# A change to a kernel

A Trainium2 kernel in Tile for eight cores. Each change is traced through the code before it is run; then its result is given, and at the end why.

## The inputs

From the reference program:

~~~python
kernel_name = 'mk_conv_seq_d2_conv_nchw256_r2_99af2b'
~~~

The reference program's inputs, by name, type and shape, before any split over the cores:

~~~text
x: bfloat16 [16, 128, 32, 32]
L0_conv_conv_w: bfloat16 [128, 128]
L0_conv_bn_gamma: bfloat16 [128]
L0_conv_bn_beta: bfloat16 [128]
L0_conv_convW_w: bfloat16 [128, 256, 3, 3]
L0_conv_convW_b: bfloat16 [128]
L0_conv_bnW_gamma: bfloat16 [128]
L0_conv_bnW_beta: bfloat16 [128]
L1_conv_W: bfloat16 [128, 128]
L1_conv_b: bfloat16 [128]
~~~

## The kernel

This version passes the check below.

~~~python
from concourse import bass, mybir
from concourse.libnrt import PhysicalAddress, logical_to_physical_core_id, get_dma_mask_from_physical
ALU = mybir.AluOpType
ACT = mybir.ActivationFunctionType
AX = mybir.AxisListType
BF = mybir.dt.bfloat16
F32 = mybir.dt.float32
POOL = mybir.EngineType.Pool
G = [list(range(8))]
NEG = -1.0e30
W36 = 36
WV = 34
KO = [4, 0, 1, 2, 3, 5, 6, 7, 8]
ROUNDS = [(0, 0, 8), (0, 8, 14), (1, 0, 7), (1, 7, 14), (1, 14, 22), (0, 14, 22), (0, 22, 32), (1, 22, 28), (1, 28, 32)]
GROUPS = [(0, 0, 14), (1, 0, 14), (1, 14, 22), (0, 14, 22), (0, 22, 32), (1, 22, 32)]
GRP = [0, 0, 1, 1, 2, 3, 4, 5, 5]
BANKS = [(0, 0, 16), (0, 16, 32), (1, 0, 16), (1, 16, 28), (1, 28, 32)]
I16 = mybir.dt.int16
def input_shard_spec():
    return {"x": (("core_a", "core_b", "hbm"), None, None, None)}
def _mask_count(m):
    return bin(m).count("1")
def kernel(tc, ins, outs):
    nc = tc.nc
    with tc.sbuf_pool(name="sb", bufs=1) as sb, tc.psum_pool(name="cv", bufs=1) as cvp, tc.psum_pool(name="rot", bufs=3) as rot:
        with tc.manual_schedule():
            _body(tc, nc, ins, outs[0], sb, cvp, rot)
def _body(tc, nc, ins, out, sb, cvp, rot):
    V, S, P, T = nc.vector, nc.scalar, nc.gpsimd, nc.tensor
    x = ins["x"]
    ov = out[:, :, :, :].rearrange("b c h w -> c b (h w)")
    def tl(shape, dt, name):
        return sb.tile(shape, dt, name=name)
    xin = [tl([128, 32, 32], BF, f"xin{i}") for i in range(2)]
    wxn = tl([128, 128, 9], BF, "wxn")
    wrn = tl([128, 128, 9], BF, "wrn")
    cwn = tl([128, 128], BF, "cwn")
    l1n = tl([128, 128], BF, "l1n")
    vecs = {n: tl([128, 1], BF, n) for n in ("g2", "g1", "be1", "be2")}
    b1m = tl([128, 128], BF, "b1m")
    ones = tl([128, 512], BF, "ones")
    ident = tl([128, 128], BF, "ident")
    g2f = tl([128, 1], F32, "g2f")
    sg = tl([128, 1], F32, "sg")
    g2a = tl([128, 1], F32, "g2a")
    gh = tl([128, 1], F32, "gh")
    bh = tl([128, 1], F32, "bh")
    bg = tl([128, 1], F32, "bg")
    l1a = tl([128, 128], BF, "l1a")
    ida = tl([128, 128], BF, "ida")
    eps1 = tl([128, 1], F32, "eps1")
    eps2 = tl([128, 1], F32, "eps2")
    dum = tl([128, 512], BF, "dum")
    dsc = tl([128, 1], F32, "dsc")
    wx = tl([128, 9, 128], BF, "wx")
    wr = tl([128, 9, 128], BF, "wr")
    cw = tl([128, 2, 128], BF, "cw")
    l1 = tl([128, 128], BF, "l1")
    lohi = tl([128, 2, 2, 512], BF, "lohi")
    junk = tl([128, 512], BF, "junk")
    junkv = tl([128, 512], BF, "junkv")
    st1 = tl([128, 2, 4], F32, "st1")
    bst = tl([128, 4, 6], F32, "bst")
    mv = tl([128, 4, 2], F32, "mv")
    sta1 = tl([128, 8, 8], F32, "sta1")
    tot1 = tl([128, 8], F32, "tot1")
    c1 = tl([128, 6, 4], F32, "c1")
    sbz = [tl([128, 4, 256], BF, f"sbz{i}") for i in range(2)]
    pq = [tl([128, 4, 256], BF, f"pq{i}") for i in range(2)]
    rt = [tl([128, 32, 32], BF, f"rt{i}") for i in range(2)]
    yp = tl([128, 68, W36], BF, "yp")
    med = tl([128, 66, 2, 16], BF, "med")
    km = tl([128, 20, WV], I16, "km")
    kt = tl([128, 20, WV], I16, "kt")
    kmed = tl([128, 18, 2, 16], I16, "kmed")
    kmm = tl([128, 18, 2, 16], I16, "kmm")
    st2 = tl([128, 2, 5], F32, "st2")
    sta2 = tl([128, 8, 10], F32, "sta2")
    c2 = tl([128, 9], F32, "c2")
    mr = [tl([128, r1 - r0, 2, 16], BF, f"mr{n}") for n, (i, r0, r1) in enumerate(ROUNDS)]
    rr = [tl([128, r1 - r0, 2, 16], BF, f"rr{n}") for n, (i, r0, r1) in enumerate(ROUNDS)]
    oc = [tl([128, 32 * (r1 - r0)], BF, f"oc{n}") for n, (i, r0, r1) in enumerate(GROUPS)]
    bigS = [tl([128, 3, 32 * (r1 - r0)], BF, f"bigS{n}") for n, (i, r0, r1) in enumerate(GROUPS)]
    bigX = [tl([128, 4, 32 * (r1 - r0)], BF, f"bigX{n}") for n, (i, r0, r1) in enumerate(GROUPS)]
    gsem = [(2 + 2 * n, 3 + 2 * n) for n in range(len(GROUPS))]
    nsem = 2 + 2 * len(GROUPS)
    cv = [cvp.tile([128, 16, 32], F32, name=f"cv{c}") for c in range(5)]
    def vec(eng, key, name):
        eng.dma_start(out=vecs[key][:], in_=ins[name][:].rearrange("(p f) -> p f", f=1))
    cww = ins["L0_conv_convW_w"][:, :, :, :].rearrange("o i kh kw -> o (i kh kw)")
    xs = x[:, :, :, :].rearrange("b c h w -> b c (h w)")
    nc.sync.dma_start(out=wxn[:].rearrange("p a b -> p (a b)"), in_=cww[:, 1152:2304])
    S.dma_start(out=cwn[:], in_=ins["L0_conv_conv_w"][:, :])
    nc.sync.dma_start(out=xin[0][:].rearrange("p h w -> p (h w)"), in_=xs[0])
    nc.sync.dma_start(out=xin[1][:].rearrange("p h w -> p (h w)"), in_=xs[1])
    V.memset(dsc[:], 1.0)
    S.activation(dsc[:], dsc[:], ACT.Sqrt)
    nc.sync.dma_start(out=wrn[:].rearrange("p a b -> p (a b)"), in_=cww[:, 0:1152])
    vec(S, "g2", "L0_conv_bnW_gamma")
    pid = nc.sync.partition_id()
    V.memset(dum[:].bitcast(mybir.dt.uint32), 0)
    V.memset(ones[:], 1.0)
    V.memset(eps1[:], 4.0e-5)
    V.memset(eps2[:], 1.0e-5)
    P.memset(b1m[:], 0.0)
    P.memset(ident[:], 0.0)
    P.affine_select(out=ident[:], in_=ident[:], compare_op=ALU.not_equal, fill=1.0, base=0,
                    pattern=[[-1, 128]], channel_multiplier=1)
    P.memset(yp[:, 0:68:67, :], NEG)
    P.memset(yp[:, 33:35, :], NEG)
    for i in range(2):
        P.memset(yp[:, 34 * i + 1:34 * i + 33, 16:18], NEG)
    vec(P, "g1", "L0_conv_bn_gamma")
    vec(P, "be1", "L0_conv_bn_beta")
    vec(P, "be2", "L0_conv_bnW_beta")
    P.dma_start(out=b1m[0:1, :], in_=ins["L1_conv_b"][:].rearrange("(a f) -> a f", a=1))
    P.dma_start(out=l1n[:], in_=ins["L1_conv_W"][:, :])
    for k in range(5):
        T.matmul(cv[0][:].rearrange("p r w -> p (r w)"), dum[:, 0:128], dum[:], start=True, stop=True)
    def transposes(pairs, ps=None):
        if ps is None:
            ps = rot.tile([128, 4, 128], F32, name="tps", tag="rot")[:]
        for j, (s, rhs) in enumerate(pairs):
            T.matmul(ps[:, j, :], s, rhs[:], start=True, stop=True)
        return ps
    def taps(c, src, w, first, last, n0=0, n1=9):
        i, a, b = BANKS[c]
        for n, k in list(enumerate(KO))[n0:n1]:
            dh, dw = k // 3 - 1, k % 3 - 1
            r0, r1 = max(a, -dh), min(b, 32 - dh)
            q0, q1 = max(0, -dw), min(32, 32 - dw)
            T.matmul(cv[c][:, r0 - a:r1 - a, q0:q1], w[:, n, :],
                     src[i][:, r0 + dh:r1 + dh, q0 + dw:q1 + dw],
                     start=(first and n == 0), stop=(last and n == 8))
    ps0 = transposes([(wxn[:, :, k], ident) for k in KO[0:4]])
    ps1 = transposes([(wxn[:, :, k], ident) for k in KO[4:8]])
    ps2 = transposes([(wxn[:, :, 8], ident), (cwn[:, :], ident)])
    S.activation(wx[:, 0:4, :], ps0, ACT.Copy)
    S.activation(cw[:, 0, :], ps2[:, 1, :], ACT.Copy)
    S.activation(cw[:, 1, :], ps2[:, 1, :], ACT.Copy, scale=-1.0)
    S.activation(wx[:, 4:8, :], ps1, ACT.Copy)
    S.activation(wx[:, 8:9, :], ps2[:, 0:1, :], ACT.Copy)
    for i in range(2):
        xr = xin[i][:].rearrange("p (r two) w -> p two r w", two=2)
        for t, op in ((0, ALU.add), (1, ALU.subtract)):
            V.tensor_tensor(lohi[:, t, i, :].rearrange("p (r w) -> p r w", w=32), xr[:, 0], xr[:, 1], op)
    V.tensor_copy(g2f[:], vecs["g2"][:])
    V.tensor_scalar(sg[:], g2f[:], 0.0, 2.0, ALU.is_ge, ALU.mult)
    V.tensor_scalar(sg[:], sg[:], -1.0, None, ALU.add)
    V.tensor_scalar(gh[:], vecs["g1"][:], 0.5, None, ALU.mult)
    V.tensor_scalar(bh[:], vecs["be1"][:], 0.5, None, ALU.mult)
    V.tensor_scalar(g2a[:], vecs["g2"][:], sg[:, 0:1], 1.0e-20, ALU.mult, ALU.max)
    taps(0, xin, wx, True, False, 0, 4)
    z = []
    for s in range(4):
        if s < 3:
            zb = rot.tile([128, 2, 256], F32, name="z", tag="rot")[:]
        else:
            zb = cv[4][:].rearrange("p r w -> p (r w)").rearrange("p (i f) -> p i f", i=2)
        t, neg = divmod(s, 2)
        lv = lohi[:, t].rearrange("p i (f two) -> p two (i f)", two=2)
        zf = zb.rearrange("p i f -> p (i f)")
        T.matmul(zf, cw[:, 0, :], lv[:, 0], start=True, stop=False)
        T.matmul(zf, cw[:, neg, :], lv[:, 1], start=False, stop=True)
        z.append(zb)
    def zf(s):
        return z[s].rearrange("p i f -> p (i f)")
    S.activation(junk[:], zf(1), ACT.Copy, scale=1.0 / 512, accum_out=st1[:, 0, 1:2])
    S.activation(junk[:], zf(1), ACT.Square, scale=512.0 ** -0.5, accum_out=st1[:, 1, 1:2])
    for s in (0, 2, 3):
        V.bn_stats(bst[:, s, :], zf(s))
    for s in (0, 2, 3):
        V.bn_aggr(mv[:, s, :], bst[:, s, :])
    V.tensor_copy(st1[:, 0, 0:4:2], mv[:, 0:4:2, 0])
    V.tensor_copy(st1[:, 0, 3:4], mv[:, 3, 0:1])
    for s in (0, 2, 3):
        V.scalar_tensor_tensor(st1[:, 1, s:s + 1], mv[:, s, 0:1], mv[:, s, 0:1], mv[:, s, 1:2], ALU.mult, ALU.add)
    V.reciprocal(bg[:], g2a[:])
    V.tensor_scalar(bg[:], bg[:], vecs["be2"][:], None, ALU.mult)
    shared = [sta1[:], sta2[:]] + [b[:] for b in bigS + bigX]
    with tc.collective(replica_groups=G, shared_outs=shared, sems=nsem + 1) as cc:
        sems = cc.sems
        inc = cc.remote_dma_broadcast_einops(sta1[:], st1[:].rearrange("p a b -> p (a b)"), remote_sem=sems[0], repeat="R p f -> S p R f", local_sem=sems[-1])
        cc.wait_inc(sems[0], inc, acquire=[sta1[:]])
        taps(0, xin, wx, True, False, 4, 9)
        def cvt(c):
            return cv[c][:].rearrange("p r w -> p (r w)").rearrange("p (j o) -> p j o", j=4)
        ps0 = transposes([(wrn[:, :, k], ident) for k in KO[0:4]], cvt(2))
        ps1 = transposes([(wrn[:, :, k], ident) for k in KO[4:8]], cvt(3))
        S.activation(wr[:, 0:4, :], ps0, ACT.Copy)
        S.activation(wr[:, 4:8, :], ps1, ACT.Copy)
        taps(1, xin, wx, True, False)
        taps(2, xin, wx, True, False)
        taps(3, xin, wx, True, False, 0, 6)
        V.tensor_reduce(tot1[:], sta1[:].rearrange("p r f -> p f r"), AX.X, ALU.add)
        V.tensor_tensor(c1[:, 0, :], tot1[:, 0:4], tot1[:, 0:4], ALU.mult)
        V.tensor_scalar(c1[:, 4, :], tot1[:, 0:4], gh[:, 0:1], -0.125, ALU.mult, ALU.mult)
        V.scalar_tensor_tensor(c1[:, 1, :], tot1[:, 4:8], 8.0, c1[:, 0, :], ALU.mult, ALU.subtract)
        V.tensor_scalar(c1[:, 1, :], c1[:, 1, :], 0.0, None, ALU.max)
        S.activation(c1[:, 2, :], c1[:, 1, :], ACT.Sqrt, bias=eps1[:, 0:1], scale=1.0 / 64)
        V.reciprocal(c1[:, 2, :], c1[:, 2, :])
        V.tensor_scalar(c1[:, 3, :], c1[:, 2, :], gh[:, 0:1], None, ALU.mult)
        for s in range(4):
            V.scalar_tensor_tensor(c1[:, 5, s:s + 1], c1[:, 2, s:s + 1], c1[:, 4, s:s + 1], bh[:], ALU.mult, ALU.add)
        def relu_in(i, k0, k1, s):
            f = slice(16 * k0, 16 * k1)
            S.activation(sbz[i][:, s, f], z[s][:, i, f], ACT.Relu, bias=c1[:, 5, s:s + 1], scale=c1[:, 3, s:s + 1])
        def idwt(E, i, k0, k1):
            f = slice(16 * k0, 16 * k1)
            E.tensor_tensor(pq[i][:, 0:2, f], sbz[i][:, 0:2, f], sbz[i][:, 2:4, f], ALU.add)
            E.tensor_tensor(pq[i][:, 2:4, f], sbz[i][:, 0:2, f], sbz[i][:, 2:4, f], ALU.subtract)
            rv = rt[i][:].rearrange("p (k rp) (j cp) -> p rp k j cp", rp=2, cp=2)[:, :, k0:k1]
            pv = pq[i][:].rearrange("p (rp t) (k j) -> p rp t k j", rp=2, j=16)[:, :, :, k0:k1]
            for rp in range(2):
                E.tensor_tensor(rv[:, rp, :, :, 0], pv[:, rp, 0], pv[:, rp, 1], ALU.add)
                E.tensor_tensor(rv[:, rp, :, :, 1], pv[:, rp, 0], pv[:, rp, 1], ALU.subtract)
        for k0, k1 in ((0, 9), (9, 16)):
            f = slice(16 * k0, 16 * k1)
            for s in range(3):
                relu_in(0, k0, k1, s)
            V.tensor_scalar(sbz[0][:, 3, f], z[3][:, 0, f], c1[:, 3, 3:4], c1[:, 5, 3:4], ALU.mult, ALU.add)
            V.tensor_scalar(sbz[0][:, 3, f], sbz[0][:, 3, f], 0.0, None, ALU.max)
            idwt(V, 0, k0, k1)
        for s in range(4):
            relu_in(1, 0, 16, s)
        idwt(V, 1, 0, 9)
        idwt(P, 1, 9, 16)
        ps2 = transposes([(wrn[:, :, 8], ident), (l1n[:, :], ident)])
        S.activation(wr[:, 8:9, :], ps2[:, 0:1, :], ACT.Copy)
        S.activation(l1[:], ps2[:, 1, :], ACT.Copy)
        def median(E, y, ws, dt, dst, n, sfx, E2=None, split=0, early=False, inter=False):
            m = {}
            for nm, sh in (("lo", [128, n, WV]), ("hi", [128, n, WV]), ("mn", [128, n, 2, WV]), ("mx", [128, n, 2, WV]),
                           ("md", [128, n, 2, WV]), ("tt", [128, n, 2, WV]), ("tp", [128, 2 * n, 16]), ("tq", [128, 2 * n, 16]),
                           ("ml", [128, 2 * n, 16]), ("mh", [128, 2 * n, 16]), ("p", [128, 2 * n, 2, 16]), ("q", [128, 2 * n, 2, 16]),
                           ("f", [128, 2 * n, 2, 16]), ("g", [128, 2 * n, 2, 16]), ("tm", [128, 2 * n, 2, 16])):
                m[nm] = tl(sh, dt, nm + sfx)
            rows = y[:, 1:1 + 2 * n, :].rearrange("p (k t) w -> p k t w", t=2)
            u = bass.AP(y.tensor, y.offset, [list(y.ap[0]), [2 * ws, n], [3 * ws, 2], [1, WV]])
            lob = m["lo"][:].unsqueeze(2).broadcast_to([128, n, 2, WV])
            hib = m["hi"][:].unsqueeze(2).broadcast_to([128, n, 2, WV])
            def cols(t, a, b):
                return m[t][:].rearrange("p k t w -> p (k t) w")[:, :, a:b]
            def third(t):
                a = m[t][:]
                return bass.AP(a.tensor, a.offset + 17, [list(a.ap[0]), [WV, 2 * n], [-16, 2], [1, 16]])
            def bc(t):
                return m[t][:].unsqueeze(2).broadcast_to([128, 2 * n, 2, 16])
            tt = E.tensor_tensor
            MN, MX = ALU.min, ALU.max
            tt(m["lo"][:], rows[:, :, 0, 0:WV], rows[:, :, 1, 0:WV], MN); yield 1
            tt(m["hi"][:], rows[:, :, 0, 0:WV], rows[:, :, 1, 0:WV], MX); yield 1
            tt(m["mn"][:], lob, u, MN); yield 1
            tt(m["tt"][:], hib, u, MN); yield 1
            tt(m["tp"][:], cols("mn", 0, 16), cols("mn", 18, 34), MX); yield 1
            tt(m["mx"][:], hib, u, MX); yield 1
            tt(m["md"][:], lob, m["tt"][:], MX); yield 1
            tt(m["tq"][:], cols("mx", 0, 16), cols("mx", 18, 34), MN); yield 1
            mid = {
                "p": lambda: tt(m["p"][:], bc("tp"), third("mn"), MX),
                "q": lambda: tt(m["q"][:], bc("tq"), third("mx"), MN),
                "mh": lambda: tt(m["mh"][:], cols("md", 0, 16), cols("md", 18, 34), MX),
                "ml": lambda: tt(m["ml"][:], cols("md", 0, 16), cols("md", 18, 34), MN),
                "tm": lambda: tt(m["tm"][:], bc("mh"), third("md"), MN),
            }
            for k in (("mh", "ml", "p", "q", "tm") if early else ("p", "mh", "q", "ml", "tm")):
                mid[k](); yield 1
            tt(m["f"][:], m["p"][:], m["q"][:], MX); yield 1
            tt(m["tm"][:], bc("ml"), m["tm"][:], MX); yield 1
            parts = [(a, b) for a, b in ((0, 2 * split), (2 * split, 2 * n)) if a < b]
            for a, b in parts if inter else [(0, 2 * n)]:
                tt(m["g"][:, a:b], m["p"][:, a:b], m["q"][:, a:b], MN); yield 1
                if inter:
                    tt(m["f"][:, a:b], m["f"][:, a:b], m["tm"][:, a:b], MN); yield 1
            for a, b in [] if inter else parts:
                tt(m["f"][:, a:b], m["f"][:, a:b], m["tm"][:, a:b], MN); yield 1
            tt = (E2 or E).tensor_tensor
            for a, b in ((0, 2 * split), (2 * split, 2 * n)):
                if a < b:
                    tt(dst[:, a:b], m["g"][:, a:b], m["f"][:, a:b], MX); yield 1
        def dmed(P0, P1, sfx, split=0, early=False):
            return median(V, yp[:, 2 * P0:2 * P1 + 2, :], W36, BF, med[:, 2 * P0:2 * P1], P1 - P0, sfx, None, split, early)
        def run(g, n=99):
            for _ in range(n):
                if next(g, 0) == 0:
                    return
        def evict(n):
            i, a, b = BANKS[n]
            dst = yp[:, 34 * i + 1 + a:34 * i + 1 + b, :]
            ypv = dst.rearrange("p r (t j) -> p r j t", t=2)[:, :, 0:16, :]
            src = cv[n][:, 0:b - a]
            S.activation(ypv, src.rearrange("p r (j t) -> p r j t", t=2), ACT.Identity, scale=sg[:, 0:1], accum_out=st2[:, 0, n:n + 1])
            S.activation(junk[:, 0:32 * (b - a)], src.rearrange("p r w -> p (r w)"), ACT.Square, scale=128.0, accum_out=st2[:, 1, n:n + 1])
        taps(0, rt, wr, False, True)
        for c in (1, 2):
            taps(c, rt, wr, False, True)
        taps(3, xin, wx, True, False, 6, 9)
        taps(3, rt, wr, False, True)
        taps(4, xin, wx, True, False)
        taps(4, rt, wr, False, True)
        wps = rot.tile([128, 512], F32, name="wps", tag="rot")
        pss = {}
        def pre_b(n):
            i, r0, r1 = ROUNDS[n]
            if 3 <= n < 7:
                ps = cv[n - 2][:].rearrange("p r w -> p (r w)")
            else:
                ps = rot.tile([128, 512], F32, name="l1ps", tag="rot")[:]
            pss[n] = ps[:, 0:32 * (r1 - r0)]
            T.matmul(pss[n], b1m[:], ones[:, 0:32 * (r1 - r0)], start=True, stop=False)
        for k in range(9):
            T.matmul(wps[:], dum[:, 0:128], dum[:], start=True, stop=True)
        for n in range(5):
            evict(n)
        for n in range(7):
            pre_b(n)
        mA, mB, mD1, mD2 = dmed(0, 7, "a", 0, True), dmed(17, 24, "b"), dmed(24, 28, "d"), dmed(28, 33, "e", 3)
        mC = median(P, kt[:], WV, I16, kmed[:], 9, "c", V, 4, False, True)
        ysrc = yp[:, 14:34, 0:WV].bitcast(I16)
        run(mA, 9)
        V.tensor_scalar(km[:], ysrc, 0, 32767, ALU.is_lt, ALU.mult)
        run(mA, 1)
        V.tensor_tensor(kt[:], ysrc, km[:], ALU.bitwise_xor)
        run(mA, 7)
        run(mB, 1)
        run(mA)
        run(mC, 8)
        inc = cc.remote_dma_broadcast_einops(sta2[:], st2[:].rearrange("p a b -> p (a b)"), remote_sem=sems[1], repeat="R p f -> S p R f", local_sem=sems[-1])
        cc.wait_inc(sems[1], inc, acquire=[sta2[:]])
        run(mC, 5)
        run(mB, 11)
        V.tensor_reduce(c2[:, 0:2], sta2[:].rearrange("p r (t c) -> p t r c", t=2), AX.XY, ALU.add)
        V.scalar_tensor_tensor(c2[:, 2:3], c2[:, 0:1], c2[:, 0:1], c2[:, 1:2], ALU.mult, ALU.min)
        V.tensor_scalar(c2[:, 3:4], c2[:, 1:2], 1.0 / 16384 ** 2, 1.0e-5, ALU.mult, ALU.add)
        S.activation(c2[:, 5:6], c2[:, 2:3], ACT.Sqrt, bias=c2[:, 3:4], scale=-1.0 / 16384 ** 2)
        V.tensor_scalar(c2[:, 4:5], c2[:, 0:1], -1.0 / 16384, None, ALU.mult)
        run(mB, 1)
        run(mD1, 1)
        V.reciprocal(c2[:, 7:8], c2[:, 5:6])
        V.scalar_tensor_tensor(c2[:, 6:7], c2[:, 5:6], bg[:, 0:1], c2[:, 4:5], ALU.mult, ALU.add)
        V.tensor_scalar(c2[:, 8:9], c2[:, 7:8], 316.23, g2a[:], ALU.min, ALU.mult)
        bb = c2[:, 6:7]
        def rsrc(n):
            i, r0, r1 = ROUNDS[n]
            return yp[:, 34 * i + 1 + r0:34 * i + 1 + r1, :].rearrange("p r (t j) -> p r t j", t=2)[:, :, :, 0:16]
        def mdve(n):
            i, r0, r1 = ROUNDS[n]
            V.tensor_scalar(mr[n][:], med[:, 34 * i + r0:34 * i + r1], bb, 0.0, ALU.add, ALU.max)
        def ract(n):
            S.activation(rr[n][:], rsrc(n), ACT.Relu, bias=bb)
        def mact(n):
            i, r0, r1 = ROUNDS[n]
            S.activation(mr[n][:], med[:, 34 * i + r0:34 * i + r1], ACT.Relu, bias=bb)
        ract(0)
        mdve(0)
        V.tensor_scalar(ida[:], ident[:], c2[:, 8:9], None, ALU.mult)
        V.tensor_scalar(l1a[:], l1[:], c2[:, 8:9], None, ALU.mult)
        mdve(1)
        ract(1)
        def flat(t):
            return t[:].rearrange("p r t j -> p (r t j)")
        def pre(n):
            i, r0, r1 = ROUNDS[n]
            T.matmul(pss[n], ida[:], flat(rr[n]), start=False, stop=False)
        def warm(k):
            for _ in range(k):
                T.matmul(cv[0][:].rearrange("p r w -> p (r w)"), dum[:, 0:128], dum[:], start=True, stop=True)
        def mm(n):
            T.matmul(pss[n], l1a[:], flat(mr[n]), start=False, stop=True)
        def cols(n):
            i, r0, r1 = ROUNDS[n]
            g0 = GROUPS[GRP[n]][1]
            return slice(32 * (r0 - g0), 32 * (r1 - g0))
        def ev(n):
            S.activation(oc[GRP[n]][:, cols(n)].rearrange("p (r j t) -> p r t j", j=16, t=2),
                         pss[n].rearrange("p (r t j) -> p r t j", t=2, j=16), ACT.Copy)
        N = len(ROUNDS)
        N = len(ROUNDS)
        M = len(GROUPS)
        linc = nc.gpsimd.remote_dma_broadcast_local_sem_inc
        def send(g):
            sS, sX = (sems[k] for k in gsem[g])
            for arm in tc.SwitchCoreId([POOL], n=512):
                rank = arm.logical % 8
                dst = logical_to_physical_core_id(arm.logical - rank, arm.node_id_4)
                if rank == 0:
                    tot = [0, 0]
                    for r in range(1, 8):
                        p = logical_to_physical_core_id(arm.logical + r, arm.node_id_4)
                        tot[r >= 4] += _mask_count(get_dma_mask_from_physical(p, dst))
                    cc.wait_inc(sS, tot[0], acquire=[bigS[g][:]])
                    cc.wait_inc(sX, tot[1], acquire=[bigX[g][:]])
                    if g == M - 1:
                        cc.wait_inc(sems[-1], 2 * linc, acquire_for_writing=[st1[:], st2[:]], block_collective=True)
                else:
                    m = get_dma_mask_from_physical(int(arm) % 128, dst)
                    pa = PhysicalAddress.from_phys(dst, node_id=arm.node_id_4)
                    o = bigS[g][:, rank - 1, :] if rank < 4 else bigX[g][:, rank - 4, :]
                    cc.remote_dma(o, oc[g][:], remote_sem=(sS if rank < 4 else sX),
                                  pid=pa.pnc, routing_id=pa.rid, dma_engine_mask=m, local_sem=sems[-1])
                    if g == M - 1:
                        cc.wait_inc(sems[-1], M * _mask_count(m) + 2 * linc,
                                    acquire_for_writing=[t[:] for t in oc] + [st1[:], st2[:]], block_collective=True)
        for n in (0, 1):
            pre(n)
            mm(n)
            ev(n)
        send(0)
        ract(2)
        ract(3)
        run(mC, 3)
        run(mB, 4)
        run(mD1, 1)
        run(mB)
        warm(3)
        for n in (2, 3):
            pre(n)
        warm(1)
        mact(2)
        mact(3)
        for n in (2, 3):
            mm(n)
            ev(n)
        send(1)
        ract(4)
        run(mC, 3)
        run(mD1, 15)
        run(mD2, 1)
        run(mD1)
        ract(5)
        ract(6)
        mact(4)
        warm(7)
        pre(4)
        mm(4)
        ev(4)
        send(2)
        def kmask(a, b):
            V.tensor_scalar(kmm[:, a:b], kmed[:, a:b], 0, 32767, ALU.is_lt, ALU.mult)
        def unkey(a, b):
            kv = [t[:].rearrange("p k t w -> p (k t w)")[:, 32 * a:32 * b] for t in (kmed, kmm)]
            V.tensor_tensor(med[:, 14 + a:14 + b].rearrange("p k t w -> p (k t w)").bitcast(I16), kv[0], kv[1], ALU.bitwise_xor)
        run(mD2, 1)
        run(mC, 1)
        run(mD2, 1)
        kmask(0, 8)
        run(mD2, 1)
        unkey(0, 8)
        mact(5)
        run(mC)
        run(mD2, 1)
        kmask(8, 18)
        unkey(8, 18)
        mact(6)
        run(mD2)
        pre_b(7)
        pre_b(8)
        pre(5)
        pre(6)
        warm(1)
        mm(5)
        ev(5)
        send(3)
        mm(6)
        ev(6)
        send(4)
        mdve(7)
        mdve(8)
        ract(7)
        ract(8)
        pre(7)
        pre(8)
        for n in (7, 8):
            mm(n)
            ev(n)
        send(5)
    with tc.If(pid == 0):
        for n, (i, r0, r1) in enumerate(GROUPS):
            fs = slice(32 * r0, 32 * r1)
            nc.sync.dma_start(out=ov[:, i, fs], in_=oc[n][:])
            nc.sync.dma_start(out=ov[:, 2 + i:8:2, fs], in_=bigS[n][:])
            nc.sync.dma_start(out=ov[:, 8 + i:16:2, fs], in_=bigX[n][:])
~~~

## The check

Each version is built for the chip and then run in the instruction-level simulator with its race detector on. The run must end, and the outputs must be finite and agree with the reference within bounds. A version can fail by a data race, a semaphore race, a deadlock, NaN or inf, wrong values, a read of memory that it has not written, or a refusal by the build. The simulator fills memory that was never written with NaN and refuses most reads of bytes that still belong to an earlier tile. Tile gives a tile its slot at its first write; tiles of one tag take their slots in the order in which the code first writes them, while other ready work may be reordered; a deadlock over slots is found when the kernel is built.

## Change 1, to the kernel above

~~~diff
--- before.py
+++ after.py
@@ -82,8 +82,8 @@
     oc = [tl([128, 32 * (r1 - r0)], BF, f"oc{n}") for n, (i, r0, r1) in enumerate(GROUPS)]
     bigS = [tl([128, 3, 32 * (r1 - r0)], BF, f"bigS{n}") for n, (i, r0, r1) in enumerate(GROUPS)]
     bigX = [tl([128, 4, 32 * (r1 - r0)], BF, f"bigX{n}") for n, (i, r0, r1) in enumerate(GROUPS)]
-    gsem = [(2 + 2 * n, 3 + 2 * n) for n in range(len(GROUPS))]
-    nsem = 2 + 2 * len(GROUPS)
+    gsem = [(2 * n + 2, 2 * n + 3) for n in range(len(GROUPS) - 1)] + [(0, 2 * len(GROUPS))]
+    nsem = 2 * len(GROUPS) + 1
     cv = [cvp.tile([128, 16, 32], F32, name=f"cv{c}") for c in range(5)]
     def vec(eng, key, name):
         eng.dma_start(out=vecs[key][:], in_=ins[name][:].rearrange("(p f) -> p f", f=1))
@@ -335,7 +335,6 @@
         S.activation(c2[:, 5:6], c2[:, 2:3], ACT.Sqrt, bias=c2[:, 3:4], scale=-1.0 / 16384 ** 2)
         V.tensor_scalar(c2[:, 4:5], c2[:, 0:1], -1.0 / 16384, None, ALU.mult)
         run(mB, 1)
-        run(mD1, 1)
         V.reciprocal(c2[:, 7:8], c2[:, 5:6])
         V.scalar_tensor_tensor(c2[:, 6:7], c2[:, 5:6], bg[:, 0:1], c2[:, 4:5], ALU.mult, ALU.add)
         V.tensor_scalar(c2[:, 8:9], c2[:, 7:8], 316.23, g2a[:], ALU.min, ALU.mult)
@@ -424,7 +423,7 @@
         send(1)
         ract(4)
         run(mC, 3)
-        run(mD1, 15)
+        run(mD1, 16)
         run(mD2, 1)
         run(mD1)
         ract(5)
~~~

### Trace

1. The diff, hunk by hunk.
- Hunk 1: `gsem` becomes (2,3), (4,5), (6,7), (8,9), (10,11), (0,12), and `nsem` goes from 14 to 13. It touches the semaphores of `send` and the size of `sems`.
- Hunk 2: drops `run(mD1, 1)` before `V.reciprocal(c2[:, 7:8], ...)`. It touches the position of mD1's first op.
- Hunk 3: `run(mD1, 15)` becomes `run(mD1, 16)`.

2. Index bounds. `sems=nsem + 1` gives 14 semaphores, 0 to 13. Group 4 uses 10 and 11, and group 5 uses 0 and 12. `sems[-1]` is 13, the local semaphore, so 12 does not alias it. Index 1 stays with the sta2 broadcast. The one index with two uses is 0: the sta1 broadcast and group 5's `sS`.

3. Who increments `sems[0]`? In the first use every core broadcasts `st1` with `remote_sem=sems[0]`, and every core waits `cc.wait_inc(sems[0], inc, acquire=[sta1[:]])`. In the second use, at g = 5, ranks 1, 2 and 3 issue `cc.remote_dma(o, oc[g][:], remote_sem=(sS if rank < 4 else sX), ...)` to rank 0. Ranks 4 to 7 take index 12. Only rank 0 gets the second set and waits for it.

4. Could a group 5 increment from rank 1 reach rank 0 before rank 0's first wait is met, and stand in for a missing st1 share?
- Rank 1 sends `oc[5]`, written by `ev(7)` and `ev(8)`. These read products of `mr` and `rr`, which use `bb = c2[:, 6:7]`.
- c2 comes from the `tensor_reduce` over `sta2`, acquired by `cc.wait_inc(sems[1], inc, acquire=[sta2[:]])`. That full count includes rank 0's st2 share.
- Rank 0's `st2` is written by `evict`, from banks that `taps(c, rt, wr, ...)` filled. `rt` comes from `sbz`, then c1, `tot1` and `sta1`, acquired by rank 0's own wait on `sems[0]`.

So rank 0's first wait precedes its st2 broadcast, which precedes any rank's group 5 send. The first wait can be met only by st1 increments, on every schedule.

5. Could the second wait on `sems[0]` be met by the eight st1 increments left in the semaphore? That depends on whether `wait_inc` asks for a further `tot[0]` beyond what was already waited for, or for an absolute value. Its body is not printed. The name and the argument say an increment, and the call takes the amount added since the last wait on that semaphore. The printed code waits only once on every other semaphore, `sems[-1]` included (`M * _mask_count(m) + 2 * linc`), so no printed line uses a second wait. If it were absolute, rank 0 could read `bigS[5]` early, which would be a race. This point stays open; the printed evidence is the name and the argument alone.

6. `send` traces many arms with `n=512`. Does one arm's wait disturb another's count? Each rank 0 arm already waits on every group's `sS`, so several arms wait on one semaphore for groups 0 to 4 as well. Index 0 differs only by the base left before the switch, and that base is the same `inc` on every core. How arms share a count is not printed.

7. Does the end still consume everything? At g = 5 rank 0 waits `tot[0]` on index 0, `tot[1]` on index 12 and `2 * linc` on index 13. Ranks 1 to 7 get nothing further on index 0. Six sends per nonzero rank match `M * _mask_count(m)` with M = 6. The counts are complete.

8. mD1 trip count. For `dmed(24, 28, "d")`, n = 4 and split = 0: 8 yields, 5 from `mid`, then f and tm, then one g, one f and one dst, which is 18. Before, 1 + 1 + 15 = 17 ran ahead of `run(mD2, 1)`, with one left. Now 1 + 16 = 17, with one left. The order within mD1 and the position of its last op are unchanged.

9. Neighbours of the removed op. `run(mB, 1)` is now followed by the reciprocal of `c2[:, 5:6]`, which ScalarE's Sqrt writes. The Trainium skill warns that a same-engine read after write also needs a wait. The body has no hand-written waits on c2; Tile derives them from accesses, and the dropped op touched only mD1's tile and yp. The first mD1 op, `lo`, now runs at `run(mD1, 1)` after `run(mB, 4)`, still before its first reader. `med` rows 48 to 55 are still complete before `mact(5)`, which reads rows 48 to 55 (34 + 14 to 34 + 22).

10. Weighing. The median shift closes by count. The riskiest new access is rank 0's read of `bigS[5]` behind the reused `sems[0]`. Its ordering against the first use closes through `cc.wait_inc(sems[1], inc, acquire=[sta2[:]])`. What remains is the unseen counting in `wait_inc`, whose name points to relative counting. The forecast is a pass, with a race on that semaphore as the main alternative.

Verdict before the run: it passes the check (chance of passing: 70 in 100).

### Result

The version passed the check.

## Why change 1 passed

A near version failed with a semaphore race:

~~~text
concourse.bass_interp.WorkerRaceCondition: Worker process crashed during simulation: 1 (exit code 1)
Worker 1 raised bass_rust.SemaphoreRace: core 6 (I-3611) increments semaphore 102:collective_1_88 from 16 to 24 and is ordered neither after DVE (I-13906)'s wait for it >= 16 nor after core 0 (I-550) (incremented it to 2), core 1 (I-550) (incremented it to 4), core 4 (I-550) (incremented it to 6), core 2 (I-550) (incremented it to 8), core 6 (I-550) (incremented it to 10), core 5 (I-550) (incremented it to 12), core 3 (I-550) (incremented it to 14), core 7 (I-550) (incremented it to 16), which that wait counted: on hardware it may land first and be what that wait saw instead.
~~~

From that version to this one:

~~~diff
--- before.py
+++ after.py
@@ -83,6 +83,6 @@
     bigS = [tl([128, 3, 32 * (r1 - r0)], BF, f"bigS{n}") for n, (i, r0, r1) in enumerate(GROUPS)]
     bigX = [tl([128, 4, 32 * (r1 - r0)], BF, f"bigX{n}") for n, (i, r0, r1) in enumerate(GROUPS)]
-    gsem = [(2 * n + 2, 2 * n + 3) for n in range(len(GROUPS) - 1)] + [(0, 1)]
-    nsem = 2 * len(GROUPS)
+    gsem = [(2 * n + 2, 2 * n + 3) for n in range(len(GROUPS) - 1)] + [(0, 2 * len(GROUPS))]
+    nsem = 2 * len(GROUPS) + 1
     cv = [cvp.tile([128, 16, 32], F32, name=f"cv{c}") for c in range(5)]
     def vec(eng, key, name):
@@ -336,5 +336,4 @@
         V.tensor_scalar(c2[:, 4:5], c2[:, 0:1], -1.0 / 16384, None, ALU.mult)
         run(mB, 1)
-        run(mD1, 1)
         V.reciprocal(c2[:, 7:8], c2[:, 5:6])
         V.scalar_tensor_tensor(c2[:, 6:7], c2[:, 5:6], bg[:, 0:1], c2[:, 4:5], ALU.mult, ALU.add)
@@ -425,5 +424,5 @@
         ract(4)
         run(mC, 3)
-        run(mD1, 15)
+        run(mD1, 16)
         run(mD2, 1)
         run(mD1)
~~~

The easiest place to break was the reuse of a broadcast's semaphore for group 5's sends. In the near version `[(0, 1)]` made `sX` of group 5 `sems[1]`. The message has core 6 raise a semaphore from 16 to 24 with no order after DVE's wait for 16. Core 6 has rank 6, so its send takes `sX` and lands on core 0, where the only reader of `sta2` is the wait's DVE instruction, `V.tensor_reduce(c2[:, 0:2], sta2[:]...)`. Core 6 can send once its own `sta2` has arrived, which needs core 0's push but neither core 0's reduce nor the landing of every core's push on core 0.

In this version `sX` is `sems[12]`, used by nothing else, so that pair is gone. `sems[0]` stays shared but is ordered. On core 0 the reduce into `tot1` waits for the 16 counts, and c1, `sbz`, `rt`, the taps and `evict` follow it into `st2`. Core 0 pushes `st2` only then, and ranks 1 to 3 need that push for `c2`, hence for `oc[5]`. Their sends are thus ordered after core 0's first wait and every increment it counted.

`wait_inc` declares a gain in count, so `tot[0]` comes on top of the 16. The deciding rule comes from the message: an increment must be ordered after an earlier wait it could satisfy, or after the increments which that wait counted. The chain that satisfies it comes from the code.

On a chip. No chip run of this version is shown, and a pass in the simulator leaves that open.

The trace in hindsight. The forecast was right. Step 4 decided it, through core 0's own `st2`.

Step 9 is false: "`mact(5)`, which reads rows 48 to 55". `mact(5)` reads rows 14 to 21. Rows 48 to 55 are read by `mact(4)`, after `run(mD1)`.

Step 2's "The one index with two uses is 0" is false once local semaphores are counted: 13 is `local_sem` for both broadcasts and the sends.

Step 7's "get nothing further on index 0" holds for remote increments only, since the join pads the other arms.

Steps 5 and 6 rested on unprinted behaviour. The declared-gain rule and the per-arm totals settle both doubts, and the pass agrees. The 18 yields and 17 early trips of step 8 recount correctly.

To carry over. When a cross-core send reuses a broadcast's semaphore, check that the receiver's earlier wait, or else every increment which that wait counted, and not just the receiver's earlier push, precedes every reusing send through data the sender needs.
